# A change to a kernel

A Trainium2 kernel in raw Bass. Each change is traced through the code before it is run; then its result is given, and at the end why.

## The inputs

From the reference program:

~~~python
kernel_name = 'mk_adaln_ffn_d2_seqx_r8_12a081'
~~~

The reference program's inputs, by name, type and shape:

~~~text
x: float32 [8, 128, 512]
itok_B_2_6: int32 [8]
itok_B_0_23: int32 [8]
L0_cond_W_gate: float32 [1376, 512]
L0_cond_W_up: float32 [1376, 512]
L0_cond_W_down: float32 [512, 1376]
L0_cond_A_gate: float32 [1, 16, 16, 512]
L0_cond_B_gate: float32 [1, 16, 1376, 16]
L0_cond_A_up: float32 [1, 16, 16, 512]
L0_cond_B_up: float32 [1, 16, 1376, 16]
L0_cond_A_down: float32 [1, 16, 16, 1376]
L0_cond_B_down: float32 [1, 16, 512, 16]
L0_ffn_gate_w: float32 [1792, 512]
L0_ffn_gate_su: float32 [1792, 4]
L0_ffn_gate_sv: float32 [4, 512]
L0_ffn_up_w: float32 [1792, 512]
L0_ffn_up_su: float32 [1792, 4]
L0_ffn_up_sv: float32 [4, 512]
L0_ffn_down_w: float32 [512, 1792]
L0_ffn_down_su: float32 [512, 4]
L0_ffn_down_sv: float32 [4, 1792]
L1_cond_W: float32 [512, 512]
L1_cond_b: float32 [512]
L1_cond_lora_As: float32 [32, 512, 16]
L1_cond_lora_Bs: float32 [32, 16, 512]
L1_ffn_gate_q: int32 [1792, 512]
L1_ffn_gate_s: float32 [1792, 4]
L1_ffn_up_q: int32 [1792, 512]
L1_ffn_up_s: float32 [1792, 4]
L1_ffn_down_q: int32 [512, 1792]
L1_ffn_down_s: float32 [512, 14]
~~~

## The kernel

This version passes the check below. Parts that the changes do not touch are left out, as marked.

~~~python
from collections import namedtuple
from contextlib import ExitStack
import concourse.bass as bass
from concourse import mybir
F32 = mybir.dt.float32
F32R = mybir.dt.float32r
I32 = mybir.dt.int32
ALU = mybir.AluOpType
ACT = mybir.ActivationFunctionType
P = 128
H = 512
HK = H // P
TOK = 1024
CT = 512
CH = TOK // CT
# ... lines 16 to 25 left out
ACT_TILES = 7
# ... lines 27 to 35 left out
BB = 2 * F0 + H - BA
BP = 2 * P
NBP = NKD + H // BP
PAIRS = NB // 2
PT = TOK // PAIRS
# ... lines 41 to 46 stand in the diff
        ("cond gate/up a", "gate_up", "cond", 0, CUT, 0, 1, "split"),
        ("cond down a", "down", "cond", 0, HK, 0, 1, "split"),
        ("cond gate/up b", "gate_up", "cond", 1, NKD - CUT, CUT, 1, "split"),
        ("cond down b", "down", "cond", 1, HK, CUT, 2, "split"),
        ("ffn0 gate/up a", "gate_up", "ffn0", 0, 7, 0, 1, "scale"),
        ("ffn0 down a", "down", "ffn0", 0, HK, 0, 1, "scale"),
        ("ffn0 gate/up b", "gate_up", "ffn0", 1, 7, 7, 1, "scale"),
# ... lines 54 to 58 left out
    for name, kind, layer, part, tiles, first, loads, prep in steps:
        s0 += name == "ffn0 gate/up a"
# ... lines 61 to 69 left out
def plan_raw(phases):
    raw, counts, holder = {}, [0, 0, 0], [None, None, None]
    for ph in phases:
        for j in range(ph.tiles):
            slot = (ph.s0 + j) % 2
            if ph.layer == "ffn0" and ph.kind == "gate_up":
                if ph.part == 0 and j == 0:
                    continue
# ... lines 78 to 86 left out
def plan_scales(phases):
    scales, m, done = {}, 0, 0
    for ph in phases:
        if ph.prep != "scale":
            continue
# ... lines 92 to 100 left out
Group = namedtuple("Group", "n name k by m ea ev")
def plan_groups():
    gate_up = [("g", 0, "a"), ("g", 1, "v"), ("u", 0, "a"), ("g", 2, "v"), ("u", 1, "v"), ("u", 2, "a"), ("u", 3, "v"), ("g", 3, "v")]
    groups = []
    def add(n, name, k, by):
        last = groups[-1] if groups else None
        ea, ev = (last.ea, last.ev) if last else (0, 0)
        groups.append(Group(n, name, k, by, len(groups), ea + (by == "a"), ev + (by == "v")))
    for part in range(2):
        n = part * (ACT_TILES + HK)
        for j in range(ACT_TILES):
            for name, k, by in gate_up:
                add(n + j, name, k, by)
        n += ACT_TILES
        for o, ks in ((0, range(5)), (1, range(5)), (0, (5,)), (1, (5,)), (0, (6,)), (1, (6,)), (2, range(7)), (3, range(7))):
            for k in ks:
# ... lines 117 to 123 stand in the diff
    following = dict(zip(phases, phases[1:]))
    raw_of, scales_of = plan_raw(phases), plan_scales(phases)
    rounds = max(x.m for x in scales_of.values()) + 1
    groups = plan_groups()
    group_of = {(g.n, g.name, g.k): g for g in groups}
    named = {ph.name: ph for ph in phases}
    with ExitStack() as ctx:
# ... lines 131 to 138 left out
        KB = 1024
        at["top"] = (nc.sbuf_base + 63) // 64 * 64
        for name, size in (("h", 32 * KB), ("xp", 16 * KB), ("act_hi", ACT_TILES * 4 * KB), ("act_lo", ACT_TILES * 4 * KB),
# ... lines 142 to 144 left out
        h_hi = place("h_hi", [P, HK, TOK], F32R, at["h"])
        h_lo = place("h_lo", [P, HK, TOK], F32R, at["h"] + 16 * KB)
        xp = place("xp", [P, HK, TOK], F32, at["xp"])
        act_hi = place("act_hi", [P, ACT_TILES, TOK], F32R, at["act_hi"])
        act_lo = place("act_lo", [P, ACT_TILES, TOK], F32R, at["act_lo"])
# ... lines 150 to 157 left out
        y_hi = place("y_hi", [P, HK, TOK], F32R, at["lora0"])
        y_lo = place("y_lo", [P, HK, TOK], F32R, at["lora0"] + 16 * KB)
# ... lines 160 to 166 left out
        x_hi, x_lo = ({n: place(f"x{n}_{part}", [P, HK // 2, CT], F32R, x_at[n] + 4 * KB * at_half) for n in x_at}
# ... lines 168 to 176 left out
        m2_copy, diff, part_sum, up0, gate0, gate1 = ([place(f"{name}_{s}", [P, CT], F32, spare[s][n]) for s in range(2)]
                                                      for n, name in enumerate(("m2_copy", "diff", "part_sum", "up0", "gate0", "gate1")))
        b_down = place("b_down", [P, PAIRS, H], F32R, at["act_hi"] + 20 * KB)
        t_hi = place("t_hi", [P, CH, CT], F32R, at["t_hi"])
        t_rows = place("t_rows", [P, 2, TOK], F32R, at["t"])
        gate_sum = place("gate_sum", [P, 4, TOK], F32, at["h"])
        up_sum = place("up_sum", [P, 3, TOK], F32, at["h"] + 16 * KB)
        up_more = place("up_more", [P, 2, TOK], F32, at["w"])
# ... lines 185 to 192 left out
        down_sum = place("down_sum", [P, 3, TOK], F32, at["t"])
        down_more = [place(f"down_more{n}", [P, TOK], F32, x) for n, x in enumerate((at["lora_b1"], at["lora_b1"] + 4 * KB, at["h"] + 28 * KB))]
        down_extra = place("down_extra", [P, TOK], F32, at["gated"])
# ... lines 196 to 200 left out
        a_dn_raw = place("a_dn_raw", [P, NB, NKD * R], F32, at["xp"])
        pack_raw = place("pack_raw", [P, PACK], F32, at["xp"] + 4 * NB * NKD * R)
# ... lines 203 to 219 left out
        ps_gates, ps_ups, ps_downs = (ctx.enter_context(nc.psum_tensor(f"ps_{n}", [P, TOK], F32)) for n in ("gate", "up", "down"))
# ... lines 221 to 223 left out
        seven_banks = [(ps_up[0], ps_gate[1], ps_gate[0]), (ps_down[1], ps_down[0], ps_up[1])]
# ... lines 225 to 248 left out
        m_ready = sem("m_ready")
        w_prod = sem("w_prod")
# ... lines 251 to 257 left out
        seven_done, m2_copied, gate0_silu, gate1_silu = sem("seven_done"), sem("m2_copied"), sem("gate0_silu"), sem("gate1_silu")
        diff_done, part_done, rest_done = sem("diff_done"), sem("part_done"), sem("rest_done")
        gate1_done, up0_done = sem("gate1_done"), sem("up0_done")
# ... lines 261 to 264 left out
        act_read, dve_read = sem("act_read"), sem("dve_read")
        gate_done, up_done = sem("gate_done"), sem("up_done")
        half_done = [sem(f"half_done{c}") for c in range(CH)]
        unit_hi_done, unit_ready = sem("unit_hi_done"), sem("unit_ready")
        more_added, out_sum = sem("more_added"), sem("out_sum")
# ... lines 270 to 272 left out
        extra_added = sem("extra_added")
# ... lines 274 to 278 left out
        out_done = sem("out_done")
        def chunk(c):
            return slice(c * CT, (c + 1) * CT)
# ... lines 282 to 304 left out
        def piece_cols(p):
# ... lines 306 to 308 left out
            return slice(start, start + (2 * F0_TAIL if p == NKD - 1 else BP))
        def by_copy(p):
            return p < len(b_copied)
        def piece_rows(p):
            return (b_rows, piece_cols(p)) if p < NKD else (b_down, slice((p - NKD) * BP, (p - NKD + 1) * BP))
        def next_piece(ph, j):
            p = {"cond gate/up a": j + 2, "cond down a": CUT + j - 1, "cond gate/up b": CUT + j + 3}[ph.name]
            first, last = (3, CUT) if ph.name == "cond gate/up a" else (CUT, NBP)
            return p if first <= p < last else None
        def pair_tokens(pair):
            return slice(pair * PT, (pair + 1) * PT)
        def quarter(n):
            return slice(n * PR, (n + 1) * PR)
        def unit_banks(ph, i, jj, c):
            if ph is phases[0] and isinstance(i, int) and 2 * i + jj == 1:
                return [ps[:, :] for ps in ps_down] if c == 0 else [ps_m[:, chunk(g)] for g in range(2)]
            return ps_gate[c], ps_up[c]
        def base_before(ph):
# ... lines 327 to 334 stand in the diff
            return max(g.m for g in groups if g.n == n)
        def last_bank(n):
            bank = group_banks[(len(groups) - ACT_TILES + n // 2) % len(group_banks)]
            return bank[:, chunk(n % 2)]
        rest_quarters = [(last_bank(n)[:, 0:CT // 2], slice(CT + part * CT // 2, CT + (part + 1) * CT // 2))
# ... lines 340 to 352 left out
        def last_part(part):
            return slice(0, last_cut) if part == 0 else slice(last_cut, ACT_TILES * P)
# ... lines 355 to 363 left out
        def tile_steps(eng, ph, step, in_loop=True, peeled=0):
# ... lines 365 to 384 left out
        pieces = (slice(0, 4 * P), slice(4 * P, 8 * P), slice(8 * P, 14 * P))
        def is_seven(ph):
            return ph is not None and ph.layer == "ffn0" and ph.kind == "gate_up"
        def tile_of(ph, j):
            return ACT_TILES * ph.part + j
        def before_pair(ph, j):
            return is_seven(ph) and j + 1 in PAIR_FIRST
        def seven_order(q):
            return (2, 6, 4, 3, 1, 5, 7) if q == 0 else (2, 3, 1, 4, 5, 6, 7)
        def seven_count(q, n):
            return 7 * q + seven_order(q).index(n) + 1
# ... lines 396 to 403 left out
        def x_block(half, c, k=None):
            start = half * HK // 2
            return xp[:, start:start + HK // 2, chunk(c)] if k is None else xp[:, start + k, chunk(c)]
# ... lines 407 to 412 left out
        def first_phase_weights(prepare, j, slot_free=lambda count: None):
# ... lines 414 to 417 left out
            elif j > 2:
# ... lines 419 to 431 left out
        def _(sp):
            def load_tile(ph, i, jj):
# ... lines 434 to 436 left out
                elif ph.t0 + 2 * i + jj == 2:
# ... lines 438 to 454 left out
                elif ph.layer == "cond1":
# ... lines 456 to 458 left out
            def load_seven(ph, j):
                here = raw_of[ph.name, j]
                if here.before is not None:
                    sp.wait_ge(w_ready, here.before)
                if here.slot == 2:
                    sp.wait_ge(pack_ready, 4)
                    sp.wait_ge(down_ready, ph.d0)
                sp.dma_start(raw_weights(ph, j), d["ffn0_gu"][ph.first + j]).then_inc(raw_in[here.slot], 16)
            for n, item in enumerate(start):
                if n == 2:
                    sp.dma_start(ids0[:, :], d["ids0"]).then_inc(ids_in[0], 16)
                if item[0] == "w":
                    half = slice(item[1] * HK * P, (item[1] + 1) * HK * P)
                    sp.dma_start(w_raw[:, 0, half], d["cond_gu"][0][:, half]).then_inc(w_first_in[item[1]], 16)
                else:
                    _, c, k = item
                    sp.dma_start(xp[:, k, chunk(c)], d["x"][k][:, chunk(c)]).then_inc(x_in[c][k], 16)
# ... lines 476 to 482 left out
            for ph in phases:
                if ph.name == "cond1":
# ... lines 485 to 490 left out
                    sp.wait_ge(seven_done, 7 * 2 * ACT_TILES)
                    sp.wait_ge(s_row_in, 16)
                    sp.dma_start(s_wide[:, :], s_row.to_broadcast([P, P * ACT_TILES])).then_inc(s_wide_in, 16)
                if ph.name == "ffn0 down a":
# ... lines 495 to 498 left out
                    sp.dma_start(xp[:, :, :], d["x"].rearrange("k p n -> p k n")).then_inc(x_again, 16)
# ... lines 500 to 517 left out
                elif ph.kind == "gate_up":
# ... lines 519 to 523 left out
                else:
                    for o in range(ph.tiles):
                        load_tile(ph, o // 2, o % 2)
                        if ph.name == "cond1" and o < 2:
                            sp.wait_ge(b1_ready, 2 * o + 2)
                            pairs_of = slice(2 * o, 2 * o + 2)
# ... lines 530 to 539 left out
            for n in range(2 * (ACT_TILES + HK)):
                part, j = divmod(n, ACT_TILES + HK)
                if n < 2:
                    sp.wait_ge(w_ready, cond1.t0 + HK - 2 + n)
                else:
# ... lines 545 to 554 stand in the diff
                    sp.dma_start(out[o][:, tokens], xp[:, o, tokens]).then_inc(out_done, 16)
            sp.wait_ge(last_sum, 3)
            sp.dma_start(out[HK - 1][:, CT + CT // 2:TOK], xp[:, HK - 1, CT + CT // 2:TOK]).then_inc(out_done, 16)
            sp.wait_ge(out_done, 16 * (CH * HK + 1))
        @block.gpsimd
        def _(pool):
# ... lines 561 to 593 left out
            def seven_sums(ph, j):
                q = tile_of(ph, j)
                raw, low = raw_weights(ph, j), w7_total[j % 2]
                pool.wait_ge(w_prod, w_prod_count(ph, 0, j))
                if j == 1:
                    pool.wait_ge(down_ready, ph.d0)
                pool.wait_ge(seven_done, 7 * (q if j == 0 else q - 1))
                half = raw.rearrange("p (r h n) -> p r h n", r=2, h=2)
                nc.gpsimd.tensor_tensor(low[:, pieces[1]].rearrange("p (r n) -> p r n", r=2), half[:, :, 0],
                                        half[:, 0:1, 1].to_broadcast([P, 2, 2 * P]), ALU.add).then_inc(w_summed, 1)
                nc.gpsimd.tensor_tensor(low[:, 12 * P:14 * P], raw[:, 4 * P:6 * P], raw[:, 6 * P:8 * P], ALU.add).then_inc(w_summed, 1)
                nc.gpsimd.tensor_tensor(low[:, 8 * P:12 * P], raw[:, 0:4 * P], raw[:, 4 * P:8 * P], ALU.subtract).then_inc(w_summed, 1)
            def seven_act_lo(ph, j, c):
                pool.wait_ge(act_hi_done, products_done(ph, j) + c + 1)
                value = (up0, gate1)[c][j % 2]
                nc.gpsimd.tensor_tensor(act_lo[:, j, chunk(c)], value[:, :], act_hi[:, j, chunk(c)].bitcast(F32),
                                        ALU.subtract).then_inc(act_ready, 1)
            for ph in (named["ffn0 gate/up a"], named["ffn0 gate/up b"]):
# ... lines 612 to 617 stand in the diff
                            seven_act_lo(ph, j - 1, 1)
                    if 1 < tile_of(ph, j + 1) and j + 1 < ACT_TILES:
                        seven_sums(ph, j + 1)
                    if j > 0 and not before_pair(ph, j):
                        seven_act_lo(ph, j - 1, 1)
                for c in range(CH):
                    seven_act_lo(ph, ACT_TILES - 1, c)
            pool.wait_ge(seven_done, 7 * 2 * ACT_TILES)
# ... lines 626 to 630 left out
            def unit_join(u):
                part, j = divmod(u, ACT_TILES)
                pool.wait_ge(dve_read, group_of[part * (ACT_TILES + HK) + j, "u", 3].ev)
                nc.gpsimd.tensor_tensor(up_sum[:, u % 3, :], up_sum[:, u % 3, :], up_more[:, u % 2, :], ALU.add).then_inc(up_done, 1)
            def unit_product(u):
                pool.wait_ge(gate_done, u + 1)
                pool.wait_ge(up_done, u + 1)
                gate = gate_sum[:, u % 4, chunk(1)]
                nc.gpsimd.tensor_tensor(gate, gate, up_sum[:, u % 3, chunk(1)], ALU.mult).then_inc(half_done[1], 1)
            def unit_lo(u):
# ... lines 641 to 655 stand in the diff
                pool.wait_ge(dve_read, group_of[n, "d", 6].ev)
                if m < 2 * HK - 2:
                    nc.gpsimd.tensor_tensor(here, here, down_sum[:, m % 3, :], ALU.add).then_inc(out_sum, 1)
                    return
                for c in range(CH):
                    nc.gpsimd.tensor_tensor(here[:, chunk(c)], here[:, chunk(c)], down_sum[:, m % 3, chunk(c)], ALU.add).then_inc(out_sum, 1)
            for part in range(2):
# ... lines 663 to 674 stand in the diff
        def _(act):
            def integers(n):
                cols = slice(0, stored_columns(n))
                act.wait_ge(int_in[int_slot(n)], 16 * (n // 2 + 1))
# ... lines 679 to 683 left out
            def tile_hi(ph, i, jj):
                s, n = slot(ph, jj, i), slice(0, columns(ph))
# ... lines 686 to 690 left out
            def hi_of_b(p):
# ... lines 692 to 696 left out
                elif p > 1:
# ... lines 698 to 739 left out
            def gate_up_tile(ph, i, jj):
                m = widths(ph, i, jj)
                for c in range(CH):
# ... lines 743 to 746 left out
                    nc.scalar.activation(gated[0:m, c, :], unit_banks(ph, i, jj, c)[0][0:m, :], ACT.Silu).then_inc(silu_done, 1)
# ... lines 748 to 756 left out
                                     gated[0:m, c, :], ACT.Copy).then_inc(act_hi_done, 1)
            def unit_silu(u):
                part, j = divmod(u, ACT_TILES)
                act.wait_ge(dve_read, group_of[part * (ACT_TILES + HK) + j, "g", 3].ev)
# ... lines 761 to 767 stand in the diff
                nc.scalar.activation(out_, group_bank(g), ACT.Copy, scale=group_scale(g)).then_inc(act_read, 1)
            def group_tile(n, u, begun):
                if u > 3:
                    act.wait_ge(unit_ready, u - 3)
# ... lines 772 to 778 stand in the diff
                integers(n + 2)
                if u > 1:
                    act.wait_ge(up_done, u - 1)
                scaled(group_of[n, "u", 2], up_more[:, u % 2, :])
                if begun:
                    unit_hi(u - 1)
            def group_down(n, part, o):
                m, last = HK * part + o, ACT_TILES * (part + 1) - 1
                if m > 2:
                    act.wait_ge(out_sum, m - 2)
                scaled(group_of[n, "d", 0], down_sum[:, m % 3, :])
                if o == 1:
                    unit_hi(last)
# ... lines 792 to 800 stand in the diff
            def last_tile(n, m):
                act.wait_ge(out_sum, m - 2)
                scaled(group_of[n, "l", 0], down_sum[:, m % 3, chunk(0)])
            def last_weights_hi():
# ... lines 805 to 807 left out
            def x_high(n, k):
                if n == 2:
                    act.wait_ge(sum_done, named["cond down b"].d0 + CH + 1)
                elif n == 5:
# ... lines 812 to 815 left out
            def m2_to_sbuf(q):
                act.wait_ge(seven_done, seven_count(q, 2))
                nc.scalar.activation(m2_copy[q % ACT_TILES % 2][:, :], seven_banks[q % ACT_TILES % 2][2][:, :], ACT.Copy).then_inc(m2_copied, 1)
            def piece_hi(ph, j, piece):
                q = tile_of(ph, j)
                if piece == 0:
                    act.wait_ge(w_prod, w_prod_count(ph, 0, j))
                    if j == 0 and q > 0:
                        act.wait_ge(seven_done, 7 * q)
                    value = raw_weights(ph, j)[:, 2 * P:6 * P]
                else:
                    act.wait_ge(w_summed, 3 * q + (1 if piece == 1 else 3))
                    value = w7_total[j % 2][:, pieces[piece]]
                done = w_hi_done if piece == 2 else piece_hi_done
                nc.scalar.activation(w7_hi[j % 2][:, pieces[piece]], value, ACT.Copy).then_inc(done, 1)
            def seven_act_hi(ph, j, c):
# ... lines 832 to 839 stand in the diff
                    m2_to_sbuf(q)
                if j > 0:
                    seven_act_hi(ph, j - 1, 1)
                if nxt is ph:
                    piece_hi(ph, j + 1, 0)
                    if q > 0 and not before_pair(ph, j):
                        piece_hi(ph, j + 1, 1)
                act.wait_ge(seven_done, seven_count(q, 4))
                nc.scalar.activation(gate0[j % 2][:, :], bank[:, :], ACT.Silu).then_inc(gate0_silu, 1)
                if q == 0 or before_pair(ph, j):
                    piece_hi(ph, j + 1, 1)
                if nxt is ph:
                    piece_hi(ph, j + 1, 2)
                else:
                    tile_hi(nxt, 0, 0)
                act.wait_ge(gate1_done, q + 1)
                nc.scalar.activation(gate1[j % 2][:, :], gate1[j % 2][:, :], ACT.Silu).then_inc(gate1_silu, 1)
                if nxt is not ph:
                    for c in range(CH):
                        seven_act_hi(ph, j, c)
            def down_tile(ph, o, chunks=range(CH)):
                for c in chunks:
                    if ph.name == "ffn0 down b":
                        act.wait_ge(sum_done, ph.d0 + CH * o + c + 1)
                        nc.scalar.activation(h_hi[:, o, chunk(c)], xp[:, o, chunk(c)], ACT.Copy).then_inc(h_hi_done, 1)
                    elif ph.name == "cond1":
                        act.wait_ge(sum_done, ph.d0 + CH * o + c + 1)
                        nc.scalar.activation(y_hi[:, o, chunk(c)], gated[:, c, :], ACT.Copy).then_inc(h_hi_done, 1)
            def small_t(base, scale):
                for c in range(CH):
                    act.wait_ge(t_sums, base + c + 1)
                    nc.scalar.activation(gated[0:RB, c, :], ps_m[RB:2 * RB, chunk(c)], ACT.Copy, scale=scale).then_inc(t_lo_rows, 1)
                    if base == CH and c == 0:
                        for piece in range(2):
                            piece_hi(named["ffn0 gate/up a"], 0, piece)
# ... lines 875 to 877 left out
            nc.scalar.activation(silu_first[:, :], warm[:, 0:1].bitcast(F32), ACT.Silu)
            for item in start:
                if item[0] == "w":
                    half = slice(item[1] * HK * P, (item[1] + 1) * HK * P)
                    act.wait_ge(w_first_in[item[1]], 16)
                    nc.scalar.activation(w_hi[:, 0, half], w_raw[:, 0, half], ACT.Copy).then_inc(start_hi, 1)
                else:
                    _, c, k = item
                    act.wait_ge(x_in[c][k], 16)
                    nc.scalar.activation(h_hi[:, k, chunk(c)], xp[:, k, chunk(c)], ACT.Copy).then_inc(start_hi, 1)
# ... lines 888 to 900 left out
            for ph in phases:
                def step(i, jj, nxt, ni, njj, ph=ph):
# ... lines 903 to 912 left out
                    elif is_seven(nxt):
                        for piece in range(3):
                            piece_hi(nxt, 0, piece)
                    elif nxt is not None:
# ... lines 917 to 930 left out
                def adapters_step(ph, o):
# ... lines 932 to 947 left out
                    if o == 1:
                        piece_hi(following[ph], 0, 2)
                        x_high(2, None)
                        x_high(6, None)
                    if o == 3:
                        for n, k in x_pieces[2:7]:
                            x_high(n, k)
                        m2_to_sbuf(0)
# ... lines 956 to 967 left out
                if ph.kind == "down":
                    def step_down(i, jj, nxt, ni, njj, ph=ph, step=step):
                        o = 2 * i + jj
                        if o == 0:
                            if ph.layer == "ffn0":
                                act.wait_ge(seven_done, 7 * ACT_TILES * (ph.part + 1))
                            elif ph.name != "cond1":
# ... lines 975 to 977 left out
                        elif not has_adapters(ph):
# ... lines 979 to 985 left out
            for part in range(2):
                n = part * (ACT_TILES + HK)
                for j in range(ACT_TILES):
                    group_tile(n + j, ACT_TILES * part + j, j > 0)
# ... lines 990 to 995 stand in the diff
            def link(ins):
                chain[0] += 1
                ins.then_inc(sel_step, 1)
                dve.wait_ge(sel_step, chain[0])
            def lo(out_, value, hi):
                return nc.vector.tensor_tensor(out_, value, hi.bitcast(F32), ALU.subtract)
            def tile_product(ph, i, jj):
# ... lines 1003 to 1005 left out
                nc.vector.tensor_tensor(raw[:, 0:n], raw[:, 0:n], ps_m[:, 0:n], ALU.mult).then_inc(w_prod, 1)
            def pair_product(ph, first, g):
                dve.wait_ge(m_ready, scales_of[ph.name, first].m + g + 1)
                for n, j in enumerate((first, first + 1)):
                    if g == 0:
                        dve.wait_ge(raw_in[raw_of[ph.name, j].slot], raw_count(ph, 0, j))
                    raw = raw_weights(ph, j)[:, g * HK * P:(g + 1) * HK * P].rearrange("p (k n) -> p k n", n=P)
                    scale = ps_m[:, :].rearrange("p (k t n) -> p k t n", t=2, n=P)[:, :, n]
                    nc.vector.tensor_tensor(raw, raw, scale, ALU.mult).then_inc(w_prod, 1)
            def tile_lo(ph, i, jj):
                s, n = slot(ph, jj, i), slice(0, columns(ph))
# ... lines 1017 to 1055 left out
            def pack_rows():
# ... lines 1057 to 1063 left out
                for a in (0, 2):
                    link(nc.vector.tensor_scalar(sel[:, a + 1:a + 2], sel[:, a:a + 1], -2.0, 1.0, ALU.mult, ALU.add))
                for q in range(3):
                    link(nc.vector.tensor_scalar(sel[:, 11:12], sel[:, 10:11], float(q), None, ALU.is_equal))
                    for a in range(2):
                        link(nc.vector.tensor_tensor(sel[:, 4 + 2 * q + a:5 + 2 * q + a], sel[:, 2 + a:3 + a], sel[:, 11:12], ALU.mult))
            def pack_long_factors():
                dve.wait_ge(pack_hi_done, 2)
                nc.vector.tensor_scalar(pack_raw[:, 0:F1], pack_raw[:, 0:F1], sel[:, 0:1], None, ALU.mult).then_inc(pack_step, 1)
                dve.wait_ge(pack_step, 1)
                nc.vector.scalar_tensor_tensor(out=pack_long[:, :], in0=pack_long[:, :].bitcast(F32), scalar=sel[:, 1:2],
                                               in1=pack_raw[:, 0:F1], op0=ALU.mult, op1=ALU.add).then_inc(pack_ready, 1)
            def pack_short_factors():
                for q in range(3):
                    a = 4 + 2 * q
                    dve.wait_ge(pack_ready, q + 1)
                    nc.vector.tensor_scalar(short_part[:, :], pack_raw[:, F1:PACK], sel[:, a:a + 1], None, ALU.mult).then_inc(pack_step, 1)
                    dve.wait_ge(pack_step, q + 2)
                    nc.vector.scalar_tensor_tensor(out=pack_short[:, q, :], in0=short_hi[:, :].bitcast(F32), scalar=sel[:, a + 1:a + 2],
                                                   in1=short_part[:, :], op0=ALU.mult, op1=ALU.add).then_inc(pack_ready, 1)
            def gate_up_tile(ph, i, jj):
                m = widths(ph, i, jj)
                for c in range(CH):
# ... lines 1087 to 1089 left out
                    nc.vector.tensor_tensor(gated[0:m, c, :], gated[0:m, c, :], unit_banks(ph, i, jj, c)[1][0:m, :], ALU.mult).then_inc(prod_done, 1)
# ... lines 1091 to 1099 left out
                   act_hi[0:m, j, chunk(c)].rearrange("p a n -> p (a n)")).then_inc(act_ready, 1)
            def added(g, here):
                dve.wait_ge(group_ready, g.m + 1)
                return nc.vector.scalar_tensor_tensor(out=here, in0=group_bank(g), scalar=group_scale(g), in1=here,
                                                      op0=ALU.mult, op1=ALU.add)
# ... lines 1105 to 1113 stand in the diff
                added(group_of[n, "g", 1], gate).then_inc(dve_read, 1)
                dve.wait_ge(dve_read, group_of[n, "g", 1].ev)
                added(group_of[n, "g", 2], gate).then_inc(dve_read, 1)
                dve.wait_ge(act_read, group_of[n, "u", 0].ea)
                added(group_of[n, "u", 1], up).then_inc(dve_read, 1)
                if begun:
                    unit_product(u - 1)
                dve.wait_ge(act_read, group_of[n, "u", 2].ea)
                added(group_of[n, "u", 3], more).then_inc(dve_read, 1)
                dve.wait_ge(dve_read, group_of[n, "g", 2].ev)
                added(group_of[n, "g", 3], gate).then_inc(dve_read, 1)
            def group_down(n, part, o):
                m = HK * part + o
                both, more = down_sum[:, m % 3, :], down_more[m % 3][:, :]
                dve.wait_ge(act_read, group_of[n, "d", 0].ea)
# ... lines 1129 to 1144 stand in the diff
                dve.wait_ge(act_read, group_of[n, "l", 0].ea)
                added(group_of[n, "l", 1], both).then_inc(dve_read, 1)
                dve.wait_ge(out_sum, HK)
                added(group_of[n, "l", 2], here).then_inc(dve_read, 1)
                for k, before, to in ((3, 2, here), (4, 1, both), (5, 3, here), (6, 4, both)):
                    dve.wait_ge(dve_read, group_of[n, "l", before].ev)
                    added(group_of[n, "l", k], to).then_inc(dve_read, 1)
                dve.wait_ge(dve_read, group_of[n, "l", 6].ev)
                nc.vector.tensor_tensor(here, here, both, ALU.add).then_inc(last_sum, 1)
                for n, (bank, tokens) in enumerate(rest_quarters):
                    dve.wait_ge(rest_ready, n + 1)
                    rest = xp[:, HK - 1, tokens]
                    nc.vector.tensor_tensor(rest, rest, bank, ALU.add).then_inc(last_sum, 1)
            def last_weights():
# ... lines 1159 to 1161 left out
                nc.vector.tensor_tensor(weights, weights, wide, ALU.mult).then_inc(last_scaled, 1)
# ... lines 1163 to 1166 left out
            def x_sum(n, k):
# ... lines 1168 to 1171 left out
                nc.vector.tensor_tensor(x_part(x_total[n], k), first, second, ALU.subtract if n in (3, 4) else ALU.add).then_inc(x_summed, 1)
            def x_low(n, k):
                dve.wait_ge(x_hi_done, x_count(n, k))
                low, value, hi = x_part(x_lo[n], k), x_value(n, k), x_part(x_hi[n], k)
                if n == 7:
                    nc.vector.scalar_tensor_tensor(out=low, in0=value, scalar=-1.0, in1=hi.bitcast(F32),
                                                   op0=ALU.mult, op1=ALU.subtract).then_inc(x_ready, 1)
                else:
                    lo(low, value, hi).then_inc(x_ready, 1)
            def piece_lo(ph, j, piece):
                q, cols = tile_of(ph, j), pieces[piece]
# ... lines 1183 to 1188 left out
            def block_sums(ph, j, part):
                raw, low = raw_weights(ph, j), w7_total[j % 2]
                half = raw.rearrange("p (r h n) -> p r h n", r=2, h=2)
                if part == 0:
                    nc.vector.tensor_tensor(low[:, pieces[1]].rearrange("p (r n) -> p r n", r=2), half[:, :, 0],
                                            half[:, 0:1, 1].to_broadcast([P, 2, 2 * P]), ALU.add).then_inc(w_summed, 1)
                elif part == 1:
                    nc.vector.tensor_tensor(low[:, 12 * P:14 * P], raw[:, 4 * P:6 * P], raw[:, 6 * P:8 * P], ALU.add).then_inc(w_summed, 1)
                else:
                    nc.vector.tensor_tensor(low[:, 8 * P:12 * P], raw[:, 0:4 * P], raw[:, 4 * P:8 * P], ALU.subtract).then_inc(w_summed, 1)
            def first_weights(ph):
# ... lines 1200 to 1202 left out
                nc.vector.tensor_tensor(raw, raw, ps_gates[:, :], ALU.mult).then_inc(w_prod, 1)
# ... lines 1204 to 1208 left out
            def seven_products(ph, j):
                dve.wait_ge(gate0_silu, tile_of(ph, j) + 1)
                dve.wait_ge(up0_done, tile_of(ph, j) + 1)
                nc.vector.tensor_tensor(up0[j % 2][:, :], up0[j % 2][:, :], gate0[j % 2][:, :], ALU.mult).then_inc(prod_done, 1)
                dve.wait_ge(gate1_silu, tile_of(ph, j) + 1)
                bank = seven_banks[j % 2][1]
                nc.vector.tensor_tensor(gate1[j % 2][:, :], gate1[j % 2][:, :], bank[:, :], ALU.mult).then_inc(prod_done, 1)
            def seven_gate1(ph, j):
                q = tile_of(ph, j)
                bank, more = (ps_down[0], part_sum[j % 2]) if q == 0 else (seven_banks[j % 2][0], diff[j % 2])
                if j > 1:
                    dve.wait_ge(act_ready, products_done(ph, j - 1))
                dve.wait_ge(seven_done, seven_count(q, 6))
                if q == 0:
                    dve.wait_ge(part_done, 1)
                nc.vector.tensor_tensor(gate1[j % 2][:, :], bank[:, :], more[:, :], ALU.add).then_inc(gate1_done, 1)
            def seven_diff(ph, j):
                q, (_, bank, _) = tile_of(ph, j), seven_banks[j % 2]
# ... lines 1227 to 1240 stand in the diff
                if q > 0:
                    seven_diff(ph, j)
                else:
                    dve.wait_ge(down_ready, ph.d0)
                    dve.wait_ge(w_prod, 2)
                    block_sums(ph, 1, 0)
                if nxt is ph and not before_pair(ph, j):
                    piece_lo(ph, j + 1, 0)
                dve.wait_ge(diff_done, q + 1)
                dve.wait_ge(seven_done, seven_count(q, 1))
# ... lines 1251 to 1256 stand in the diff
                if q == 0:
                    seven_gate1(ph, j)
                    for part in (1, 2):
                        block_sums(ph, 1, part)
# ... lines 1261 to 1266 stand in the diff
                    piece_lo(ph, j + 1, 2)
                else:
                    dve.wait_ge(act_ready, products_done(ph, j))
# ... lines 1270 to 1278 stand in the diff
                    seven_products(ph, j)
            def down_tile(ph, o, chunks=range(CH)):
                for c in chunks:
                    n = ph.d0 + CH * o + c
                    here = xp[:, o, chunk(c)]
                    dve.wait_ge(down_ready, n + 1)
                    if ph.name == "cond down a":
                        nc.vector.tensor_copy(here, ps_down[c][:, :]).then_inc(sum_done, 1)
                    elif ph.name == "cond1":
                        if o > 0:
                            dve.wait_ge(h_ready, h_seen(ph) + CH * (o - 1) + c + 1)
                        nc.vector.tensor_scalar(gated[:, c, :], down_bank(ph, o, c)[:, :], bias[:, o:o + 1], None, ALU.add).then_inc(sum_done, 1)
                    else:
                        nc.vector.tensor_tensor(here, here, down_bank(ph, o, c)[:, :], ALU.add).then_inc(sum_done, 1)
                for c in range(CH):
                    here = xp[:, o, chunk(c)]
                    hs = h_seen(ph) + CH * o + c + 1
                    if ph.name == "ffn0 down b":
                        dve.wait_ge(h_hi_done, hs)
                        lo(h_lo[:, o, chunk(c)], here, h_hi[:, o, chunk(c)]).then_inc(h_ready, 1)
                    elif ph.name == "cond1":
                        dve.wait_ge(h_hi_done, hs)
                        lo(y_lo[:, o, chunk(c)], gated[:, c, :], y_hi[:, o, chunk(c)]).then_inc(h_ready, 1)
            def small_t(base, scale):
                n = base - CH
                for c in range(CH):
                    dve.wait_ge(t_lo_rows, n + c + 1)
                    nc.vector.scalar_tensor_tensor(out=gated[0:RB, c, :], in0=ps_m[0:RB, chunk(c)], scalar=scale,
                                                   in1=gated[0:RB, c, :], op0=ALU.mult, op1=ALU.add).then_inc(t_added, 1)
                    dve.wait_ge(t_added, n + c + 1)
                    nc.vector.tensor_tensor(gated[0:RB, c, :], gated[0:RB, c, :], seg_mask[0:RB, :], ALU.mult).then_inc(t_masked, 1)
                    if base == CH and c == 0:
                        first_weights(named["ffn0 gate/up a"])
# ... lines 1312 to 1314 left out
            for n, item in enumerate(start):
                dve.wait_ge(start_hi, n + 1)
                if item[0] == "w":
                    half = slice(item[1] * HK * P, (item[1] + 1) * HK * P)
                    lo(w_lo[:, 0, half], w_raw[:, 0, half], w_hi[:, 0, half]).then_inc(start_lo, 1)
                else:
                    _, c, k = item
                    lo(h_lo[:, k, chunk(c)], xp[:, k, chunk(c)], h_hi[:, k, chunk(c)]).then_inc(start_lo, 1)
# ... lines 1323 to 1329 left out
            for c in range(CH):
                dve.wait_ge(t_sums, c + 1)
                nc.vector.scalar_tensor_tensor(out=gated[:, c, :], in0=ps_m[:, chunk(c)], scalar=0.5, in1=seg_mask[:, :],
                                               op0=ALU.mult, op1=ALU.mult).then_inc(t_masked, 1)
# ... lines 1334 to 1338 left out
            for ph in phases:
# ... lines 1340 to 1343 left out
                def step(i, jj, nxt, ni, njj, ph=ph):
# ... lines 1345 to 1354 left out
                    elif is_seven(nxt):
                        for piece in range(3):
                            piece_lo(nxt, 0, piece)
                    elif nxt is not None:
# ... lines 1359 to 1372 left out
                def adapters_step(ph, o):
# ... lines 1374 to 1387 left out
                    elif o == 1:
# ... lines 1389 to 1392 left out
                    elif o == 2:
# ... lines 1394 to 1449 left out
        def _(pe):
            def sums(ps, m, s, col, ks, rhs_hi, rhs_lo, rows=lambda k: P, before=lambda k: None, start=True, stop=False):
                last = None
                for n, k in enumerate(ks):
                    before(k)
                    r = rows(k)
                    cols = slice(col + k * P, col + k * P + m)
# ... lines 1457 to 1517 left out
            def seven_free(q, n):
                before = bank_before(q)
                if (q, n) == (1, 3):
                    pe.wait_ge(gate1_done, 1)
                if n == 2 and before is not None:
                    pe.wait_ge(up0_done, before + 1)
                elif n == 3 and before is not None:
                    pe.wait_ge(prod_done, products_done(named["cond1"], 0) - CH * (2 * ACT_TILES - before - 1))
                elif n == 1 and before is not None:
                    pe.wait_ge(gate1_done, before + 1)
# ... lines 1528 to 1535 left out
                elif n == 7:
                    pe.wait_ge(gate0_silu, q + 1)
            def seven_tile(ph, j):
# ... lines 1539 to 1542 left out
                for n in seven_order(q):
# ... lines 1544 to 1556 left out
                    last.then_inc(seven_done, 1)
# ... lines 1558 to 1597 left out
            def group(g, hi, lo):
                bank, col = group_bank(g), (g.k + HK * (g.name == "u")) * P
# ... lines 1600 to 1608 left out
            def last_rest():
                pe.wait_ge(last_ready, 2)
                for n, (bank, tokens) in enumerate(rest_quarters):
                    if n == 1:
                        pe.wait_ge(act_read, groups[-ACT_TILES].ea)
# ... lines 1614 to 1621 left out
            def bank_free(g):
# ... lines 1623 to 1627 left out
                if before.by == "a":
                    pe.wait_ge(act_read, before.ea)
                else:
                    pe.wait_ge(dve_read, before.ev)
# ... lines 1632 to 1819 left out
~~~

## The check

Each version is built for the chip and then run in the instruction-level simulator with its race detector on. The run must end, and the outputs must be finite and agree with the reference within bounds. A version can fail by a data race, a semaphore race, a deadlock, NaN or inf, wrong values, a read of memory that it has not written, or a refusal by the build. The simulator fills memory that was never written with NaN and refuses most reads of bytes that still belong to an earlier tile.

## Change 1, to the kernel above

~~~diff
--- before.py
+++ after.py
@@ -41,6 +41,7 @@
 PR = 2 * R
 assert 4 * PR == P
 WARM = 12
+EXTRA = (0, 1, 4)
 Phase = namedtuple("Phase", "name kind layer part tiles first t0 s0 g0 d0 loads prep")
 def plan_phases():
     steps = [
@@ -117,7 +118,7 @@
                 if (part, o) == (1, HK - 1):
                     add(n + o, "l", k, "a" if k == 0 else "v")
                 else:
-                    add(n + o, "d", k, "a" if k in (0, 2) or (o, k) == (1, 4) else "v")
+                    add(n + o, "d", k, "a" if k in (0, 2) or (part, o, k) == EXTRA else "v")
     return groups
 def adaln_ffn(nc, d, out):
     phases = plan_phases()
@@ -327,8 +328,6 @@
             return {"cond down b": CH, "cond1": CH + CH * HK}[ph.name]
         def stored_columns(n):
             return WT if n % (ACT_TILES + HK) < ACT_TILES else ACT_TILES * P
-        def halves_done(u, c):
-            return u + 1 - c * ((u + 1) // ACT_TILES)
         def int_slot(n):
             return (named["cond1"].s0 + HK - 2 + n) % 2
         def last_group(n):
@@ -545,10 +544,10 @@
                     sp.wait_ge(int_done, n - 1)
                 src = d["ffn1_gu"][ACT_TILES * part + j] if j < ACT_TILES else d["ffn1_dn"][part, j - ACT_TILES]
                 sp.dma_start(w_int[:, int_slot(n), 0:stored_columns(n)], src).then_inc(int_in[int_slot(n)], 16)
-            for o in range(HK):
+            for o in (0, 1, 3):
                 for c in range(CH):
                     if o < HK - 1:
-                        sp.wait_ge(out_sum, HK + o + 1 + (o == HK - 2 and c))
+                        sp.wait_ge(out_sum, HK + o + 1)
                     else:
                         sp.wait_ge(last_sum, c + 1)
                     tokens = chunk(c) if (o, c) != (HK - 1, 1) else slice(CT, CT + CT // 2)
@@ -612,6 +611,11 @@
                 if ph.part:
                     seven_sums(ph, 0)
                 for j in range(ACT_TILES):
+                    if tile_of(ph, j) == 1:
+                        seven_sums(ph, j + 1)
+                        for c in range(CH):
+                            seven_act_lo(ph, 0, c)
+                        continue
                     if j > 0:
                         seven_act_lo(ph, j - 1, 0)
                         if before_pair(ph, j):
@@ -641,15 +645,15 @@
                 pool.wait_ge(unit_hi_done, u + 1)
                 j = u % ACT_TILES
                 nc.gpsimd.tensor_tensor(act_lo[:, j, :], gate_sum[:, u % 4, :], act_hi[:, j, :].bitcast(F32), ALU.subtract).then_inc(unit_ready, 1)
-            def extra_sum(part):
-                here = xp[:, 1, :]
-                pool.wait_ge(act_read, group_of[part * (ACT_TILES + HK) + ACT_TILES + 1, "d", 4].ea)
+            def extra_sum():
+                here = xp[:, EXTRA[1], :]
+                pool.wait_ge(act_read, group_of[ACT_TILES + EXTRA[1], "d", EXTRA[2]].ea)
                 nc.gpsimd.tensor_tensor(here, here, down_extra[:, :], ALU.add).then_inc(extra_added, 1)
             def down_sums(part, o):
                 n, m = part * (ACT_TILES + HK) + ACT_TILES + o, HK * part + o
                 here = xp[:, o, :]
-                if o == 1:
-                    pool.wait_ge(extra_added, part + 1)
+                if (part, o) == EXTRA[:2]:
+                    pool.wait_ge(extra_added, 1)
                 pool.wait_ge(dve_read, group_of[n, "d", 5].ev)
                 nc.gpsimd.tensor_tensor(here, here, down_more[m % 3][:, :], ALU.add).then_inc(more_added, 1)
                 pool.wait_ge(more_added, m + 1)
@@ -663,12 +667,12 @@
                 for j in range(ACT_TILES):
                     u = part * ACT_TILES + j
                     unit_join(u)
-                    if j + 1 < ACT_TILES:
-                        unit_product(u)
+                    unit_product(u)
                     if j > 0:
                         unit_lo(u - 1)
                 unit_lo(ACT_TILES * (part + 1) - 1)
-                extra_sum(part)
+                if part == EXTRA[0]:
+                    extra_sum()
                 for o in range(HK - part):
                     down_sums(part, o)
         @block.scalar
@@ -761,7 +765,7 @@
                 nc.scalar.activation(gate_sum[:, u % 4, :], gate_sum[:, u % 4, :], ACT.Silu).then_inc(gate_done, 1)
             def unit_hi(u):
                 for c in range(CH):
-                    act.wait_ge(half_done[c], halves_done(u, c))
+                    act.wait_ge(half_done[c], u + 1)
                 nc.scalar.activation(act_hi[:, u % ACT_TILES, :], gate_sum[:, u % 4, :], ACT.Copy).then_inc(unit_hi_done, 1)
             def scaled(g, out_):
                 act.wait_ge(group_ready, g.m + 1)
@@ -772,7 +776,7 @@
                 scaled(group_of[n, "g", 0], gate_sum[:, u % 4, :])
                 if u > 2:
                     for c in range(CH):
-                        act.wait_ge(half_done[c], halves_done(u - 3, c))
+                        act.wait_ge(half_done[c], u - 2)
                 scaled(group_of[n, "u", 0], up_sum[:, u % 3, :])
                 if begun:
                     unit_silu(u - 1)
@@ -792,9 +796,7 @@
                 scaled(group_of[n, "d", 2], down_more[m % 3][:, :])
                 if o == 0:
                     unit_silu(last)
-                if o == 1:
-                    if part:
-                        act.wait_ge(extra_added, part)
+                if (part, o, 4) == EXTRA:
                     scaled(group_of[n, "d", 4], down_extra[:, :])
                 if n + 2 < 2 * (ACT_TILES + HK):
                     integers(n + 2)
@@ -832,8 +834,22 @@
                 act.wait_ge(prod_done, products_done(ph, j) + c + 1)
                 value = (up0, gate1)[c][j % 2]
                 nc.scalar.activation(act_hi[:, j, chunk(c)], value[:, :], ACT.Copy).then_inc(act_hi_done, 1)
+            def second_seven_tile(ph, bank):
+                m2_to_sbuf(1)
+                act.wait_ge(seven_done, seven_count(1, 4))
+                nc.scalar.activation(gate0[1][:, :], bank[:, :], ACT.Silu).then_inc(gate0_silu, 1)
+                piece_hi(ph, 2, 0)
+                seven_act_hi(ph, 0, 0)
+                piece_hi(ph, 2, 1)
+                seven_act_hi(ph, 0, 1)
+                piece_hi(ph, 2, 2)
+                act.wait_ge(gate1_done, 2)
+                nc.scalar.activation(gate1[1][:, :], gate1[1][:, :], ACT.Silu).then_inc(gate1_silu, 1)
             def seven_tile(ph, j, nxt):
                 q, (_, _, bank) = tile_of(ph, j), seven_banks[j % 2]
+                if q == 1:
+                    second_seven_tile(ph, bank)
+                    return
                 if j > 0:
                     seven_act_hi(ph, j - 1, 0)
                 if q > 0:
@@ -990,6 +1006,9 @@
                 for o in range(HK - part):
                     group_down(n + ACT_TILES + o, part, o)
             last_tile(2 * (ACT_TILES + HK) - 1, 2 * HK - 1)
+            for c in range(CH):
+                act.wait_ge(out_sum, 2 * HK - 1 + c)
+                act.dma_start(out[HK - 2][:, chunk(c)], xp[:, HK - 2, chunk(c)]).then_inc(out_done, 16)
         @block.vector
         def _(dve):
             chain = [0]
@@ -1105,9 +1124,8 @@
             def unit_product(u):
                 dve.wait_ge(gate_done, u + 1)
                 dve.wait_ge(up_done, u + 1)
-                tokens = chunk(0) if (u + 1) % ACT_TILES else slice(0, TOK)
-                gate = gate_sum[:, u % 4, tokens]
-                nc.vector.tensor_tensor(gate, gate, up_sum[:, u % 3, tokens], ALU.mult).then_inc(half_done[0], 1)
+                gate = gate_sum[:, u % 4, chunk(0)]
+                nc.vector.tensor_tensor(gate, gate, up_sum[:, u % 3, chunk(0)], ALU.mult).then_inc(half_done[0], 1)
             def group_tile(n, u, begun):
                 gate, up, more = gate_sum[:, u % 4, :], up_sum[:, u % 3, :], up_more[:, u % 2, :]
                 dve.wait_ge(act_read, group_of[n, "g", 0].ea)
@@ -1129,16 +1147,16 @@
                 added(group_of[n, "d", 1], both).then_inc(dve_read, 1)
                 dve.wait_ge(act_read, group_of[n, "d", 2].ea)
                 added(group_of[n, "d", 3], more).then_inc(dve_read, 1)
+                if (part, o, 4) != EXTRA:
+                    dve.wait_ge(dve_read, group_of[n, "d", 1].ev)
+                    added(group_of[n, "d", 4], both).then_inc(dve_read, 1)
                 if o == 0:
                     unit_product(ACT_TILES * (part + 1) - 1)
-                if o != 1:
-                    dve.wait_ge(dve_read, group_of[n, "d", 1].ev)
-                    added(group_of[n, "d", 4], both).then_inc(dve_read, 1)
             def group_down_more(n, part, o):
                 dve.wait_ge(dve_read, group_of[n, "d", 3].ev)
                 added(group_of[n, "d", 5], down_more[(HK * part + o) % 3][:, :]).then_inc(dve_read, 1)
             def group_down_end(n, part, o):
-                dve.wait_ge(dve_read, group_of[n, "d", 1 if o == 1 else 4].ev)
+                dve.wait_ge(dve_read, group_of[n, "d", 1 if (part, o, 4) == EXTRA else 4].ev)
                 added(group_of[n, "d", 6], down_sum[:, (HK * part + o) % 3, :]).then_inc(dve_read, 1)
             def last_tile(n, m):
                 both, here = down_sum[:, m % 3, chunk(0)], xp[:, HK - 1, chunk(0)]
@@ -1227,14 +1245,19 @@
                 dve.wait_ge(m2_copied, q + 1)
                 dve.wait_ge(seven_done, seven_count(q, 3))
                 nc.vector.tensor_tensor(diff[j % 2][:, :], bank[:, :], m2_copy[j % 2][:, :], ALU.subtract).then_inc(diff_done, 1)
+            def seven_up0(ph, j):
+                q, bank = tile_of(ph, j), seven_banks[j % 2][2]
+                dve.wait_ge(rest_done, q + 1)
+                dve.wait_ge(seven_done, seven_count(q, 7))
+                nc.vector.tensor_tensor(up0[j % 2][:, :], bank[:, :], part_sum[j % 2][:, :], ALU.add).then_inc(up0_done, 1)
             def seven_tile(ph, j, nxt):
-                q, (bank_a, bank_b, bank_c) = tile_of(ph, j), seven_banks[j % 2]
+                q, (bank_a, bank_b, _) = tile_of(ph, j), seven_banks[j % 2]
                 d, e = diff[j % 2], part_sum[j % 2]
-                if j > 0:
+                if j > 0 and q != 1:
                     seven_products(ph, j - 1)
                 if nxt is not ph:
                     tile_product(nxt, 0, 0)
-                elif before_pair(ph, j):
+                elif before_pair(ph, j) and q != 1:
                     pair_product(ph, j + 1, 0)
                 elif q > 0 and j not in PAIR_FIRST:
                     tile_product(ph, 0, j + 1)
@@ -1251,6 +1274,9 @@
                 nc.vector.tensor_tensor(e[:, :], bank_a[:, :], d[:, :], ALU.add).then_inc(part_done, 1)
                 if before_pair(ph, j):
                     pair_product(ph, j + 1, 1)
+                    if q == 1:
+                        seven_up0(ph, 0)
+                        seven_products(ph, 0)
                     piece_lo(ph, j + 1, 0)
                 if nxt is ph and not before_pair(ph, j):
                     piece_lo(ph, j + 1, 1)
@@ -1261,6 +1287,8 @@
                 dve.wait_ge(part_done, q + 1)
                 dve.wait_ge(seven_done, seven_count(q, 5))
                 nc.vector.tensor_tensor(e[:, :], e[:, :], bank_b[:, :], ALU.subtract).then_inc(rest_done, 1)
+                if q == 0:
+                    pair_product(ph, j + 2, 0)
                 if before_pair(ph, j):
                     piece_lo(ph, j + 1, 1)
                 elif nxt is ph:
@@ -1270,9 +1298,7 @@
                     tile_lo(nxt, 0, 0)
                 if q > 0:
                     seven_gate1(ph, j)
-                dve.wait_ge(rest_done, q + 1)
-                dve.wait_ge(seven_done, seven_count(q, 7))
-                nc.vector.tensor_tensor(up0[j % 2][:, :], bank_c[:, :], e[:, :], ALU.add).then_inc(up0_done, 1)
+                    seven_up0(ph, j)
                 if before_pair(ph, j):
                     piece_lo(ph, j + 1, 2)
                 if nxt is not ph:
~~~

### Trace

1. Hunks in diff order:
- `EXTRA = (0, 1, 4)`; `plan_groups` gives one "a" group at k=4 instead of two.
- `halves_done` is dropped.
- The SP output loop becomes `(0, 1, 3)`, and its `out_sum` wait drops the term for o=2.
- Pool: a tile 1 branch (`seven_sums`, `seven_act_lo`), `extra_sum` and `extra_added` for part 0 only, `unit_product` for every unit.
- ACT: `half_done` thresholds, `d4` for EXTRA only, `second_seven_tile`, two output DMAs on `out_done`.
- DVE: half-width `unit_product`, `d4` for (1,1) and its position, `seven_up0`, and moved `pair_product` and `seven_products` for tiles 0 and 1.

2. Output. `out_sum` rises by one for m=0..5 and by two for m=6, ending at 8. SP waits 5 for o=0 (m=4) and 6 for o=1 (m=5). ACT waits `2 * HK - 1 + c`, so 7 and 8, the two chunks of m=6. `out_done` receives 4 + 2 + 1 DMAs from SP and 2 from ACT, which is 9. SP waits 16*(2*4+1)=144, the sum of all of them, so no partial mix of the two queues meets the wait. The Trainium skill's DMA page allows a plain DMA from ACT and asks for the full count. This closes.

3. EXTRA. For (1,1), `d4` is now "v". DVE waits `d1.ev`, then adds into `both`; `group_down_end` waits `d4.ev`. For (0,1), ACT writes `down_extra`, Pool waits its `ea`, adds, and `down_sums` waits `extra_added` 1. The removed ACT wait guarded a second write of `down_extra`, which no longer exists. DVE "v" order for o=0 is k=1,3,4 and for o=1 is k=1,3 (and 4 in part 1), matching the plan's order, so the `ev` counts hold.

4. Does `unit_product(last)` after `d4` make a cycle? The `d4` group of o=0 needs act tile 4 only, and Pool runs `unit_lo(4)` at j=5. Pool's `unit_product(6)` now precedes `unit_lo(5)` and waits `gate_done` 7, which ACT gives after `d2` of o=0. That `d2` needs unit 2. Unit 5 is first used at k=5, after all of o=1's k=0..4. ACT's `unit_hi(6)` comes after `d0` of o=1 and needs both halves, neither of which depends on it. No cycle.

5. `half_done`. Both engines now increment once per unit, DVE on `half_done[0]` and Pool on `half_done[1]`. `unit_hi(u)` waits u+1 on each. Before `scaled` overwrites `up_sum[:, u % 3]`, ACT waits u-2, the product of unit u-3. For u=7 that is 5, unit 4. For u=13 it is 11, unit 10. The chunks are disjoint and each has its own semaphore.

6. Tile 0 on DVE. `seven_up0(0)` moves into tile 1. It reads `ps_gate[0]` and `part_sum[0]`. Tile 1 uses `ps_down[1], ps_down[0], ps_up[1]` and the odd scratch copies, so nothing overwrites them. The next writer of that bank is tile 2, whose n=2 has `pe.wait_ge(up0_done, before + 1)` with the preceding tile of that bank set. The helper `bank_before` is left out.

7. Tile 1 on DVE: diff, part sum, `pair_product(2, 1)`, up0(0), products(0), `piece_lo(2, 0)`. Up0(0) needs `rest_done` 1 and all of tile 0; product 7 needs `gate0_silu` 1, given by ACT in tile 0. Products(0) needs `gate1_silu` 1, which ACT gives at the end of tile 0 after `gate1_done` 1. None waits on tile 1's ACT work.

8. ACT tile 1: m2 copy, silu, `piece_hi(2,0)`, act_hi(0,0), `piece_hi(2,1)`, act_hi(0,1), `piece_hi(2,2)`. The `w7_hi[0]` overwrite follows `seven_done` of (1,4), value 11, so tile 0's seven products are finished. `piece_hi(2,1)` waits `w_summed` 7. Pool's new branch runs `seven_sums(2)` first, waiting for `w_prod` from DVE and `seven_done` 7, with no direct wait on ACT. It then does both `seven_act_lo(0, c)`, each after `act_hi_done`. DVE's `piece_lo(2,0)` waits for a piece that depends only on earlier DVE work. This closes.

9. Scratch reuse at tile 2: `gate1[0]` is overwritten after `act_ready` covers tile 0, and `seven_up0(2)` follows `seven_gate1(2)` in DVE program order, so Pool has read `up0[0]`. `gate0[0]` is overwritten after ACT's `seven_act_hi(1, 0)`, whose `prod_done` count lies beyond products(0). On `diff[1]` and `part_sum[1]`, nothing changed.

10. The moved `pair_product(ph, 2, 0)` now stands in tile 0 before `piece_lo(1, 2)`. It waits `m_ready` and `raw_in` of tiles 2 and 3. Could either need `piece_lo(1, 2)`? Raw has three slots (`counts = [0, 0, 0]`, and SP tests `here.slot == 2`). Tiles 1, 2 and 3 fit distinct slots, but the assignment lines are left out. `m_ready` comes from PE, whose position for that scale matmul is also left out. If it stood after a product of tile 1 using piece 2, a cycle would follow; the printed lines show none. Before the change the same wait stood ahead of `seven_diff(1)`, so the scale did not depend on that.

11. Is the `w_prod` order kept? Pair increments come in the order (2,0) twice, then (2,1) twice, with no other `w_prod` increment printed between, so counts for tiles 2 and 3 are unchanged. `q == 1` lies inside `if before_pair(ph, j)`, requiring 2 in PAIR_FIRST. The narrowed conditional and the new `pair_product(ph, j + 2, 0)` are consistent with that.

12. Operands: all new instructions are forms already legal here. Pool touches SBUF only, and each DVE instruction takes at most one PSUM tensor input.

13. The riskiest change is the earlier `pair_product(ph, 2, 0)`, a possible deadlock resting on unseen lines. The riskiest new access is the late read of `ps_gate[0]`, closed by tile 2's `up0_done` wait. No printed line yields a fault, so the forecast is a pass.

Verdict before the run: it passes the check (chance of passing: 70 in 100).

### Result

The version failed with a data race.

~~~text
RaceCondition: Single-core race (core 0)
READ(w_raw_56) without proper synchronization with prior op WRITE(w_raw_56) which is DVE instruction #206, but this READ is only synchronized with DVE instructions through #204.
Prior Instruction I-2656 : DVE TensorTensor wait:S[raw_in0]>=192 out=[dt.float32@w_raw_56_set:[[2048, 128], [1, 512]]] in=[dt.float32@w_raw_56_set:[[2048, 128], [1, 512]], dt.float32@ps_m_set:[[1024, 128], [256, 4], [1, 128]]] op=AluOpType.mult  update:S[w_prod]++1
Current Instruction I-2663 : DVE TensorTensor wait:S[m_ready]>=3 out=[dt.float32@w_raw_56_set:[[2048, 128], [1, 1024]]] in=[dt.float32@w_raw_56_set:[[2048, 128], [1, 1024]], dt.float32@ps_m_set:[[1024, 128], [1, 1024]]] op=AluOpType.mult  update:S[w_prod]++1
~~~

## Trying a fix

The message names two DVE products on one raw weight buffer. I-2656, waiting for raw_in0, is 512 columns wide with a stepped ps_m operand: the form of pair_product. I-2663, waiting for m_ready 3, is 1024 columns wide: the form of tile_product. The change adds `and q != 1` to `elif before_pair(ph, j)` in DVE's seven_tile. At q = 1 control then falls to `elif q > 0 and j not in PAIR_FIRST`, which holds as 2 starts a pair and 1 does not. So `tile_product(ph, 0, j + 1)` scales tile 2 again, after the moved `pair_product(ph, j + 2, 0)` and with no wait on w_prod. A wait would leave doubled scaling and one w_prod increment too many. The repair must drop the product: the second elif needs q > 1.

~~~diff
--- before.py
+++ after.py
@@ -1260,5 +1260,5 @@
                 elif before_pair(ph, j) and q != 1:
                     pair_product(ph, j + 1, 0)
-                elif q > 0 and j not in PAIR_FIRST:
+                elif q > 1 and j not in PAIR_FIRST:
                     tile_product(ph, 0, j + 1)
                 if q > 0:
~~~

At q = 1 neither branch runs now, so tiles 2 and 3 get each half's scale once and w_prod keeps its count. The condition differs from the old one only at q = 1, where the version before the change never reached it, so no other tile moves. The risk is a fault that the first one hid: the later up0 and products of tile 0, the shared EXTRA sums or the left-out waits. The printed counts for these agree, so a pass is likelier than not. Chance of passing: 80 in 100.

The patched version passed the check.

The run confirms that with `q > 1` the race is gone and the outputs agree with the reference; the patched version was not run on a chip. The patch cures the fault: the second scaling of tile 2 is no longer issued, and no wait is added. It gives up nothing of the change, as the first half of the pair's scaling keeps its new place in tile 0 and the second stays in tile 1. The lines that set `PAIR_FIRST` and the waits of `tile_product` are left out; that 2 starts a pair and 1 does not is inferred from the two products in the message, and the passing run agrees with it. Nesting `if q != 1:` under `elif before_pair(ph, j):` would be another place.

## Why change 1 failed

The deciding rule is that a later VectorE instruction which reads what an earlier one wrote needs a wait or an explicit drain between them; it comes from the message and the Trainium skill's VectorE page. Before the change, `elif before_pair(ph, j):` was taken at q = 1 and kept the chain from its next arm. Order alone would not make the repeated scaling right. By the code a chip would also multiply tile 2's weights a second time and compute with wrong weights, whatever the timing (not run).

The trace in hindsight. Step 7 went wrong first. Its list of DVE work for tile 1 begins at "diff", so the opening `if/elif` chain was never evaluated at q = 1. Step 1 mentions the moved `pair_product` but not the changed condition. If step 7's "None waits on tile 1's ACT work" is meant for its whole list, it is too wide: it holds for up0(0) and products(0), while `seven_diff` in the same list waits `m2_copied` 2, which ACT gives in tile 1.

Step 11 then claimed "no other `w_prod` increment printed between". It treated the false branch as doing nothing and did not follow the chain to its next printed arm, whose call ends in `.then_inc(w_prod, 1)`.

Step 10 spent its care on a possible cycle through unseen PE lines; the patched version keeps the early `pair_product` and runs to its end. Its argument from the old place does not follow, though: there the wait stood after tile 0's `piece_lo(1, 2)`, so the old version could not have shown a cycle through that piece. Step 8's "depends only on earlier DVE work" is too narrow: in ACT's queue `piece_hi(ph, 2, 0)` also stands behind the wait for `seven_done` 11, which PE gives. The step 2 count of nine output DMAs and the step 8 value 11 recount correctly. Step 13's "No printed line yields a fault" was false, since the two printed `elif` lines yield this one.

To carry over. When a condition is added to one arm of an `if/elif` chain, evaluate the whole chain for the excluded case: it may fall into a later arm and repeat work that was moved elsewhere.
